# Page-opening arithmetic moved from Pool to the vector engine, and a staging buffer for the scatter offsets with spacing between scatters

A Trainium2 kernel in raw Bass, reviewed for correctness before it was run.

## The reference

~~~python
import numpy as np
import jax
import jax.numpy as jnp
def _softmax(x, axis=-1):
    return jax.nn.softmax(x, axis=axis)
def _gelu(x):
    return jax.nn.gelu(x, approximate=True)
def _silu(x):
    return jax.nn.silu(x)
def _sigmoid(x):
    return jax.nn.sigmoid(x)
def _layernorm(x, axis=-1, eps=1e-05):
    m = jnp.mean(x, axis=axis, keepdims=True)
    v = jnp.var(x, axis=axis, keepdims=True)
    return (x - m) / jnp.sqrt(v + eps)
def _scatter_add(tgt, idx, src, axis=0):
    return tgt.at[idx].add(src)
def _segment_sum(src, seg, n):
    return jax.ops.segment_sum(src, seg, n)
kernel_name = 'mk_adaln_d1_jaxref_r8_812131'
def setup_inputs(seed: int=0):
    np.random.seed(seed)
    _w = jnp.asarray
    def _L0_attn_setup():
        import jax, jax.numpy as jnp
        import numpy as np
        DIM = 128
        HEADS = 16
        HEAD_DIM = DIM // HEADS
        def apply_rope(x):
            B, S, H, D = x.shape
            half = D // 2
            freqs = 1.0 / 10000.0 ** (jnp.arange(half, dtype=jnp.float32) / half)
            pos = jnp.arange(S, dtype=jnp.float32)
            angles = pos[:, None] * freqs[None, :]
            sin = jnp.sin(angles)[None, :, None, :]
            cos = jnp.cos(angles)[None, :, None, :]
            x1, x2 = (x[..., :half], x[..., half:])
            return jnp.concatenate([x1 * cos - x2 * sin, x1 * sin + x2 * cos], axis=-1)
        key = jax.random.key(seed)
        ks = jax.random.split(key, 5)
        x = jax.random.normal(ks[0], (2, 256, DIM), dtype=jnp.float32)
        s = 1.0 / np.sqrt(DIM)
        qkv_w = jax.random.uniform(ks[1], (3 * DIM, DIM), minval=-s, maxval=s, dtype=jnp.float32)
        qkv_b = jax.random.uniform(ks[2], (3 * DIM,), minval=-s, maxval=s, dtype=jnp.float32)
        proj_w = jax.random.uniform(ks[3], (DIM, DIM), minval=-s, maxval=s, dtype=jnp.float32)
        proj_b = jax.random.uniform(ks[4], (DIM,), minval=-s, maxval=s, dtype=jnp.float32)
        return {'x': x, 'qkv_w': qkv_w, 'qkv_b': qkv_b, 'proj_w': proj_w, 'proj_b': proj_b}
    _L0_attn_in = _L0_attn_setup()
    def _L0_ffn_setup():
        import jax, jax.numpy as jnp
        import numpy as np
        NUM_EXPERTS = 160
        TOP_K = 8
        ROUTED_SCALE = 2.5
        HIDDEN = 128
        INTER = 64
        key = jax.random.key(seed)
        ks = jax.random.split(key, 7)
        B, S = (1, 256)
        return {'hidden_states': jax.random.normal(ks[0], (B, S, HIDDEN), dtype=jnp.float32), 'router_w': jax.random.normal(ks[1], (NUM_EXPERTS, HIDDEN), dtype=jnp.float32) * 0.02, 'expert_bias': jnp.zeros((NUM_EXPERTS,), dtype=jnp.float32), 'w_gate': jax.random.normal(ks[2], (NUM_EXPERTS, INTER, HIDDEN), dtype=jnp.float32) * 0.02, 'w_down': jax.random.normal(ks[3], (NUM_EXPERTS, HIDDEN, INTER), dtype=jnp.float32) * 0.02, 'w_gate_shared': jax.random.normal(ks[4], (INTER, HIDDEN), dtype=jnp.float32) * 0.02, 'w_down_shared': jax.random.normal(ks[5], (HIDDEN, INTER), dtype=jnp.float32) * 0.02}
    _L0_ffn_in = _L0_ffn_setup()
    _L0_c = _w((lambda *s: np.random.randn(*s).astype(np.float32) * 0.05)(16, 128))
    _L0_wmod = _w((lambda *s: np.random.randn(*s).astype(np.float32) * 0.05)(128, 6 * 128) * 128 ** (-0.5))
    _d = {'L0_attn_x': _L0_attn_in['x'], 'L0_attn_qkv_w': _L0_attn_in['qkv_w'], 'L0_attn_qkv_b': _L0_attn_in['qkv_b'], 'L0_attn_proj_w': _L0_attn_in['proj_w'], 'L0_attn_proj_b': _L0_attn_in['proj_b'], 'L0_ffn_router_w': _L0_ffn_in['router_w'], 'L0_ffn_expert_bias': _L0_ffn_in['expert_bias'], 'L0_ffn_w_gate': _L0_ffn_in['w_gate'], 'L0_ffn_w_down': _L0_ffn_in['w_down'], 'L0_ffn_w_gate_shared': _L0_ffn_in['w_gate_shared'], 'L0_ffn_w_down_shared': _L0_ffn_in['w_down_shared'], 'L0_c': _L0_c, 'L0_wmod': _L0_wmod}
    _x0 = _d['L0_attn_x']
    _d['L0_attn_x'] = jax.random.normal(jax.random.fold_in(jax.random.key(seed), 1), (16, 512, 128), dtype=_x0.dtype)
    del _x0
    return _d
def reference(L0_attn_x, L0_attn_qkv_w, L0_attn_qkv_b, L0_attn_proj_w, L0_attn_proj_b, L0_ffn_router_w, L0_ffn_expert_bias, L0_ffn_w_gate, L0_ffn_w_down, L0_ffn_w_gate_shared, L0_ffn_w_down_shared, L0_c, L0_wmod):
    def _L0_attn_ref(x, qkv_w, qkv_b, proj_w, proj_b):
        import jax, jax.numpy as jnp
        import numpy as np
        DIM = 128
        HEADS = 16
        HEAD_DIM = DIM // HEADS
        def apply_rope(x):
            B, S, H, D = x.shape
            half = D // 2
            freqs = 1.0 / 10000.0 ** (jnp.arange(half, dtype=jnp.float32) / half)
            pos = jnp.arange(S, dtype=jnp.float32)
            angles = pos[:, None] * freqs[None, :]
            sin = jnp.sin(angles)[None, :, None, :]
            cos = jnp.cos(angles)[None, :, None, :]
            x1, x2 = (x[..., :half], x[..., half:])
            return jnp.concatenate([x1 * cos - x2 * sin, x1 * sin + x2 * cos], axis=-1)
        B, S, D = x.shape
        qkv = x @ qkv_w.T + qkv_b
        q, k, v = jnp.split(qkv, 3, axis=-1)
        q = q.reshape(B, S, HEADS, HEAD_DIM)
        k = k.reshape(B, S, HEADS, HEAD_DIM)
        v = v.reshape(B, S, HEADS, HEAD_DIM)
        q = apply_rope(q)
        k = apply_rope(k)
        scale = 1.0 / np.sqrt(HEAD_DIM)
        attn = jnp.einsum('bqhd,bkhd->bhqk', q, k) * scale
        mask = jnp.triu(jnp.ones((S, S), dtype=bool), k=1)
        attn = jnp.where(mask[None, None], -1000000000.0, attn)
        attn = jax.nn.softmax(attn, axis=-1)
        out = jnp.einsum('bhqk,bkhd->bqhd', attn, v).reshape(B, S, D)
        return out @ proj_w.T + proj_b
    def _L0_ffn_ref(hidden_states, router_w, expert_bias, w_gate, w_down, w_gate_shared, w_down_shared):
        import jax, jax.numpy as jnp
        import numpy as np
        NUM_EXPERTS = 160
        TOP_K = 8
        ROUTED_SCALE = 2.5
        HIDDEN = 128
        INTER = 64
        B, S, H = hidden_states.shape
        x = hidden_states.reshape(-1, H)
        T = x.shape[0]
        logits = x @ router_w.T + expert_bias[None, :]
        probs = jax.nn.sigmoid(logits)
        top_w, top_idx = jax.lax.top_k(probs, TOP_K)
        top_w = top_w / (jnp.sum(top_w, axis=-1, keepdims=True) + 1e-09)
        top_w = top_w * ROUTED_SCALE
        combine = jnp.zeros((T, NUM_EXPERTS), dtype=x.dtype)
        combine = combine.at[jnp.arange(T)[:, None], top_idx].set(top_w)
        h1 = jax.nn.silu(jnp.einsum('th,eih->eti', x, w_gate))
        h1w = h1 * combine.T[:, :, None]
        routed = jnp.einsum('eti,ehi->th', h1w, w_down)
        shared = jax.nn.silu(x @ w_gate_shared.T) @ w_down_shared.T
        return (routed + shared).reshape(B, S, H)
    x = L0_attn_x
    mod = (_silu(L0_c) @ L0_wmod).reshape(L0_c.shape[0], 6, 1, -1)
    sa, ca, ga, sb, cb, gb = (mod[:, 0], mod[:, 1], mod[:, 2], mod[:, 3], mod[:, 4], mod[:, 5])
    ga = (2 * (ga >= 0) - 1) * jnp.maximum(jnp.abs(ga), 0.25)
    gb = (2 * (gb >= 0) - 1) * jnp.maximum(jnp.abs(gb), 0.25)
    h = _layernorm(x, axis=-1) * (1 + ca) + sa
    x = x + ga * _L0_attn_ref(h, L0_attn_qkv_w, L0_attn_qkv_b, L0_attn_proj_w, L0_attn_proj_b)
    h = _layernorm(x, axis=-1) * (1 + cb) + sb
    x = x + gb * _L0_ffn_ref(h, L0_ffn_router_w, L0_ffn_expert_bias, L0_ffn_w_gate, L0_ffn_w_down, L0_ffn_w_gate_shared, L0_ffn_w_down_shared)
    return x
_drawn_inputs = setup_inputs
def setup_inputs(seed=0):
    import zlib
    import numpy as np
    out = dict(_drawn_inputs(seed))
    spreads = {'L0_ffn_expert_bias': (0.0, 0.8)}
    factors = {'L0_attn_qkv_w': 5.559,
     'L0_attn_qkv_b': 6.662,
     'L0_attn_proj_w': 4.401,
     'L0_attn_proj_b': 4.331,
     'L0_ffn_router_w': 8.0,
     'L0_ffn_w_gate': 8.0,
     'L0_ffn_w_down': 8.0,
     'L0_ffn_w_gate_shared': 8.0,
     'L0_ffn_w_down_shared': 8.0,
     'L0_c': 3.022,
     'L0_wmod': 2.897}
    for name, (base, spread) in spreads.items():
        noise = np.random.default_rng([zlib.crc32(name.encode()), seed]).standard_normal(out[name].shape)
        drawn = base * np.exp(spread * noise) if base else spread * noise
        out[name] = jnp.asarray(drawn.astype(out[name].dtype))
    for name, factor in factors.items():
        out[name] = (out[name] * factor).astype(out[name].dtype)
    return out
~~~

## The kernel before

This version passed the check below.

Parts that the change does not touch are left out, as marked.

~~~python
from contextlib import ExitStack
import concourse.bass as bass
import concourse.mybir as mybir
from concourse.alu_op_type import AluOpType as ALU
F32, BF16, I32, U32 = mybir.dt.float32, mybir.dt.bfloat16, mybir.dt.int32, mybir.dt.uint32
ACT = mybir.ActivationFunctionType
AX = mybir.AxisListType
P = 128
NB, S, D = 16, 512, 128
NT = S // P
H, HD = 16, 8
NE, TOPK, INTER = 160, 8, 64
GRP = 4
PAGED = 14
FULL = NB - PAGED
SPAN = S * TOPK // P
NPAGE = NE + PAGED * SPAN
NGRP = NPAGE // GRP
PCOL = -(-PAGED * SPAN // P)
PAIRS = NE // 2
WIDE = 32
NWIDE = NE // WIDE
SLOTS = 8
MAXROW = 48
Q_RUNS = ((0, (0, 0, 0)), (3, (1, 1)), (5, (2,)))
K_RUNS = ((0, (0, 1, 2)), (3, (0, 1)), (5, (0,)))
EPS = 1e-5
SCALE = 1.0 / HD ** 0.5
NEG = -3.0e38
WROW = INTER + D
PACK = GRP * INTER + GRP * D // 2
TAKEN = float(2 ** 18)
TILES = 7
DEEP = 8
AHEAD = 4
SWITCH = 50
LEFT = 20
# ... lines 38 to 65 left out
def build(nc, x, wts, brow, wexp, wpack, wds, const, constb, restb, constd, out):
    with ExitStack() as ctx:
        def sb(name, shape, dt=F32):
            return ctx.enter_context(nc.sbuf_tensor(name, shape, dt))
        def sem(name):
            return ctx.enter_context(nc.semaphore(name))
        qd = nc.dram_tensor("q_stacks", (NB, 2, 64, 8 * S), BF16, kind="Internal").ap()
        kd = nc.dram_tensor("k_stacks", (NB, 2, 64, 8 * S), BF16, kind="Internal").ap()
        pages = nc.dram_tensor("pages", (NPAGE * P, D), F32, kind="Internal").ap()
        results = nc.dram_tensor("results", (NPAGE * P, D), F32, kind="Internal").ap()
        eb_d = nc.dram_tensor("eb_parts", (1, 3 * NE), BF16, kind="Internal").ap()
        ends_d = nc.dram_tensor("page_ends", (1, PAGED * NE), F32, kind="Internal").ap()
        table_d = nc.dram_tensor("page_table", (PCOL * P,), I32, kind="Internal").ap()
# ... lines 79 to 124 left out
        var = sb("var", [P, NT])
        rstd = sb("rstd", [P, NT])
        xn = work[:, 0, :].rearrange("p (t d) -> p t d", d=D)
        hT, rest, full, rot_a, rot_b = (work[:, k, :] for k in range(1, 6))
# ... lines 129 to 135 left out
        onorm = sb("onorm", [P, NT, D])
        on_att = sb("on_att", [P, 2, S])
        onT, att = on_att[:, 0, :], on_att[:, 1, :]
        stat2 = sb("stat2", [P, NT, 6])
        mv2 = sb("mv2", [P, NT, 2])
        var2 = sb("var2", [P, NT])
        rstd2 = sb("rstd2", [P, NT])
        xn2 = sb("xn2", [P, NT, D])
        h2T = sb("h2T", [P, S])
        h2 = sb("h2", [P, NT, D])
        logit = sb("logit", [P, NT, NE])
        free_rows = sb("free_rows", [P, GRP, D])
        logit_cut = on_att[:, :, :].rearrange("p a t -> p (a t)")[:, 0:NT * NE].rearrange("p (t k) -> p t k", k=NE)
        chosen = sb("chosen", [P, NT, NE], BF16)
        v8 = sb("v8", [P, NT, TOPK])
        i8 = sb("i8", [P, NT, TOPK], U32)
        j8 = sb("j8", [P, NT, TOPK], U32)
        hit = sb("hit", [P, NT, TOPK, TOPK])
        pos8 = sb("pos8", [P, NT, TOPK])
        sg = sb("sg", [P, NT, TOPK])
        sg_sum = sb("sg_sum", [P, NT])
        pos_all = sb("pos_all", [P, PAGED, NT * TOPK], U32)
        wts_all = sb("wts_all", [P, PAGED, NT * TOPK])
        step_p = sb("step_p", [P, 2, NE])
        place = xn2[:, :, :].rearrange("p t d -> p (t d)")[:, 0:2 * NE].rearrange("p (t k) -> p t k", k=NE)
        split = on_att[:, :, :].rearrange("p a t -> p (a t)").bitcast(BF16)[:, 0:3 * NT * NE] \
            .rearrange("p (t g k e) -> p t g k e", t=NT, g=NWIDE, k=3)
        page_bc = sb("page_bc", [P, 2, NE])
        rows_deep = sb("rows_deep", [P, 2, 2, NE])
        rows = rows_deep[0:1, :, :, :]
        filled_deep = sb("filled_deep", [P, NE], BF16)
        filled = filled_deep[0:1, :]
        fill = sb("fill", [1, NE])
        total = sb("total", [1, NE])
        newp_i = sb("newp_i", [1, NE], I32)
        newp = sb("newp", [1, NE])
        endp = sb("endp", [1, 2, NE])
        curd = sb("curd", [1, NE])
        opened = sb("opened", [1, NE])
        max_banks = ctx.enter_context(nc.psum_tensor("max_banks", [P, 2, S], F32))
        exp_banks = ctx.enter_context(nc.psum_tensor("exp_banks", [P, 2, S], F32))
        bank = [b[:, i, :] for b in (max_banks, exp_banks) for i in range(2)] + \
            [ctx.enter_context(nc.psum_tensor(f"bank{i}", [P, 512], F32)) for i in range(4, 8)]
        MX, ST, MC, PV, MA, MB = bank[0:2], bank[2:4], bank[4], bank[5], bank[6], bank[7]
        s_w, s_const, s_x, s_zero, s_set, s_zfill, s_rest = (
            sem(n) for n in ("s_w", "s_const", "s_x", "s_zero", "s_set", "s_zfill", "s_rest"))
        s_modd, s_modp, s_moda = sem("s_modd"), sem("s_modp"), sem("s_moda")
        s_eb, s_ebd, s_deep = sem("s_eb"), sem("s_ebd"), sem("s_deep")
        pre_d = Events(sem("pre_d"), ["stats", "aggr", "var", "xn", "q_a", "q_b", "q", "k_a", "k_b", "k"])
        pre_g = Events(sem("pre_g"), ["rstd", "q_rest", "q_3", "k_rest", "k_3"])
        pre_a = Events(sem("pre_a"), ["hT", "q_1", "q_2", "k_1", "v", "k_2"])
        pre_p = Events(sem("pre_p"), ["T", "q_a", "q_b", "k_a", "k_b", "v"])
        s_store = {"q": sem("s_store_q"), "k": sem("s_store_k")}
        s_mxp, s_mxd = sem("s_mxp"), sem("s_mxd")
        fin_d = Events(sem("fin_d"), ["i3", "i2", "i1", "i0", "m1", "rest", "m2", "m3"])
        s_finp, s_fina, s_mstore = sem("s_finp"), sem("s_fina"), sem("s_mstore")
        s_ldm = [sem(f"s_ldm{c}") for c in range(4)]
        s_lde = [sem(f"s_lde{c}") for c in range(4)]
        s_exp, s_exa = sem("s_exp"), sem("s_exa")
        s_pv, s_ov, s_ot, s_rd, s_on, s_vx = (sem(n) for n in ("s_pv", "s_ov", "s_ot", "s_rd", "s_on", "s_vx"))
        post_p = Events(sem("post_p"), ["onT", "proj", "attT", "h2T", "log0", "log1", "cnt", "bc", "z0", "z1", "h2"])
        post_a = Events(sem("post_a"), ["onT", "att", "h2T", "h2T_keep", "log0", "log1", "sig", "bc", "h2"])
        post_d = Events(sem("post_d"), ["x1", "stats", "aggr", "var", "xn", "v8", "i8", "cut", "chosen",
                                        "w1", "w2", "w3", "w4", "w5", "total", "newp_i", "newp", "endp", "curd0", "jump", "filled",
                                        "step0", "zs0", "place0", "pos0", "at0", "step1", "zs1", "place1", "pos1", "at1",
                                        "pos_all", "wts", "same"])
        post_g = Events(sem("post_g"), ["rstd", "taken", "any", "fill", "past", "last", "open", "hit", "four", "two", "wts"])
        full_p = Events(sem("full_p"), ["onT", "proj", "attT", "h2T", "log0", "log1", "cT0", "cT1", "cT2"])
        full_a = Events(sem("full_a"), ["onT", "att", "h2T", "h2T_keep", "log0", "log1", "sig", "exp", "cT0", "cT1", "cT2"])
        full_d = Events(sem("full_d"), ["x1", "stats", "aggr", "var", "xn", "v8", "cut", "chosen", "w1", "w2", "w3", "w4", "w5",
                                        "one", "sig", "comb", "c1", "r1", "c2", "c3"])
        full_g = Events(sem("full_g"), ["rstd"])
        s_scat = sem("s_scat")
        s_ends = sem("s_ends")
        s_tab, s_tabd, s_pos = sem("s_tab"), sem("s_tabd"), sem("s_pos")
        SETDONE = 7
        eb_all = logit[0:1, 0:2, :].rearrange("p t k -> p (t k)").bitcast(BF16)[:, 0:3 * NE]
        eb_cut = [eb_all[:, k * NE:(k + 1) * NE] for k in range(3)]
        eb_left = logit[0:1, 2, :]
        def plain_rows(e, n):
            for w, d in enumerate((qd, kd)):
                e.dma_start(d[bass.ds(n, 1), :, MAXROW:64].rearrange("o a r (g t) -> (r g) (o a) t", t=S),
                            rest_rows[:, w:w + 1, :].broadcast_to([P, 2, S])).then_inc(s_rest, 16)
        setup = [
            {"sp": lambda e: [
                e.dma_start(xr[:, 0:NT, :], x[0].rearrange("(t p) d -> p t d", p=P)).then_inc(s_x, 16),
                e.dma_start(w_all[:, :], wts).then_inc(s_w, 16),
                e.dma_start(c_all[:, :], const).then_inc(s_const, 16),
                e.dma_start(cb_all[:, :], constb).then_inc(s_const, 16),
                e.dma_start(eb_row[:, :], brow).then_inc(s_const, 16),
                e.dma_start(wds_sb[:, :], wds).then_inc(s_const, 16),
                e.dma_start(rest_rows[:, :, :].rearrange("p w t -> p (w t)"), restb).then_inc(s_const, 16),
# ... lines 228 to 230 left out
                e.dma_start(xr[:, NT:2 * NT, :], x[1].rearrange("(t p) d -> p t d", p=P)).then_inc(s_x, 16)]},
            {"pool": lambda e: [
                e.memset(v_ext[:, :, :, :], 0.0).then_inc(s_zero, 1),
                e.wait_ge(s_zero, 1),
# ... lines 235 to 238 left out
             "dve": lambda e: [
                e.memset(mhalf[:, :], -0.5).then_inc(s_set, 1),
                e.memset(ones_f[:, :], 1.0).then_inc(s_set, 1),
                e.memset(zero_row[:, :], 0.0).then_inc(s_set, 1),
                e.memset(fill[:, :], 0.0).then_inc(s_set, 1),
                e.memset(endp[:, 1, :], float(NE)).then_inc(s_set, 1),
                e.memset(free_rows[:, :, :], 0.0).then_inc(s_set, 1)]},
            {"act": lambda e: [e.wait_ge(s_w, 16),
                               e.activation(sig_c[:, :], col["cT"], ACT.Exp, scale=-1.0).then_inc(s_moda, 1)]},
            {"dve": lambda e: [e.wait_ge(s_moda, 1),
# ... lines 249 to 251 left out
                               e.wait_ge(s_modd, 2),
                               e.tensor_tensor(silu_c[:, :], sig_c[:, :], col["cT"], ALU.mult).then_inc(s_modd, 1)]},
            {"pe": lambda e: [e.wait_ge(s_modd, 3),
                              [e.matmul(MB[:, j * NB:(j + 1) * NB], col["wmod"][:, j * D:(j + 1) * D], silu_c[:, :],
# ... lines 256 to 258 left out
            {"dve": lambda e: [
                e.wait_ge(s_modp, 1),
                e.tensor_copy(mod[:, :, :], MB[:, 0:6 * NB].rearrange("p (j n) -> p j n", n=NB)).then_inc(s_modd, 1),
                e.wait_ge(s_modd, 4),
                e.tensor_scalar(gsign[:, :, :], mod[:, 2::3, :], 0.0, 2.0, ALU.is_ge, ALU.mult).then_inc(s_modd, 1),
                e.tensor_scalar(gneg[:, :, :], mod[:, 2::3, :], -1.0, 0.25, ALU.mult, ALU.max).then_inc(s_modd, 1),
                e.wait_ge(s_modd, 6),
                e.tensor_tensor(gabs[:, :, :], mod[:, 2::3, :], gneg[:, :, :], ALU.max).then_inc(s_modd, 1),
                e.wait_ge(s_modd, 7),
                e.scalar_tensor_tensor(out=mod[:, 2::3, :], in0=gsign[:, :, :], scalar=-1.0, in1=gabs[:, :, :],
                                       op0=ALU.add, op1=ALU.mult).then_inc(s_modd, 1),
                e.tensor_scalar(mod[:, 1::3, :], mod[:, 1::3, :], 1.0, None, ALU.add).then_inc(s_modd, 1),
                e.tensor_scalar(bpv[:, :], MB[:, 6 * NB:6 * NB + 1], col["bp"], None, ALU.add).then_inc(s_modd, 1),
                e.wait_ge(s_modd, 10),
                e.tensor_scalar(ga_bp[:, :], mod[:, 2, :], bpv[:, 0:1], None, ALU.mult).then_inc(s_modd, 1)]},
            {"dve": lambda e: [
                e.wait_ge(s_const, 80),
                e.wait_ge(s_deep, 3),
                e.tensor_scalar(rows[:, 0, 1, :], iota_e[0:1, :], float(P), float(P), ALU.mult, ALU.add).then_inc(s_set, 1),
                e.tensor_copy(eb_cut[0], eb_row[:, :]).then_inc(s_eb, 1),
                e.wait_ge(s_eb, 1),
                e.tensor_tensor(eb_left, eb_row[:, :], eb_cut[0], ALU.subtract).then_inc(s_eb, 1),
                e.wait_ge(s_eb, 2),
                e.tensor_copy(eb_cut[1], eb_left).then_inc(s_eb, 1),
                e.wait_ge(s_eb, 3),
                e.tensor_tensor(eb_cut[2], eb_left, eb_cut[1], ALU.subtract).then_inc(s_eb, 1)]},
            {"sp": lambda e: [
                e.wait_ge(s_eb, 4),
# ... lines 287 to 291 left out
        MODDONE = 11
# ... lines 293 to 302 left out
        ZG = 4
        ZN = SPAN // GRP // ZG
# ... lines 305 to 311 left out
        def first_clears():
            return [{"sp": lambda e, z=z: [e.wait_ge(s_set, SETDONE - 1), clear(e, z)]} for z in range(Z0)]
        def clears(n):
            return [{"sp": lambda e, z=z: clear(e, z)} for z in range(zeros(n - 1), zeros(n))]
        def pre(n):
# ... lines 317 to 336 left out
            def norm(e, half):
                if half == 0:
                    pre_g.wait(e, "rstd", n)
                    pre_p.wait(e, "T", n - 1)
                for t in (2 * half, 2 * half + 1):
# ... lines 342 to 434 left out
        UNITS = 10
# ... lines 436 to 439 left out
        MAX_PIECES = (((3, 0),), ((2, 0), (0, 3 * P)), ((1, 0), (1, 2 * P)))
        EXP_PIECES = (((0, 0),), ((1, 0), (3, 3 * P)), ((2, 0), (2, 2 * P)))
# ... lines 442 to 494 left out
        def max_end(n):
# ... lines 496 to 516 left out
            def turn(e):
                fin_d.wait(e, "m3", n)
                pre_a.wait(e, "v", min(n + 1, NB - 1))
                for j in range(3):
                    last = e.transpose(ma_b[0:64, j * P:(j + 1) * P], rmax_part[:, j, :], identb)
# ... lines 522 to 597 left out
        def attend(q):
# ... lines 599 to 628 left out
            def norm(e):
# ... lines 630 to 637 left out
                e.tensor_tensor(onorm[:, :, 32 * c:32 * c + 32].rearrange("p t (g d) -> p t g d", g=4),
                                heads[:, :, :, 0:HD],
                                rden[:, :, :].rearrange("p t (g o) -> p t g o", o=1)
                                .broadcast_to([P, NT, 4, HD]), ALU.mult).then_inc(s_on, 1)
            return [{"act": vx}] + [{"pe": lambda e, j=j: product(e, j)} for j in (0, 1, 3, 2)] \
                + [{"act": take}, {}, {"pe": turn, "dve": norm}]
        LAG = 0
# ... lines 645 to 666 left out
                    if not todo_m:
                        steps.append({"dve": split})
                steps += behind[0:1]
                if ge:
                    units = [exp_unit(q // 4, q % 4 * UNITS + u) for q, u in ge]
                    steps.append({"pe": pair(*units), "act": lambda e, us=units: [u[3](e) for u in us]})
                steps += behind[1:2]
            if i == NB:
                steps += attend(4 * NB - 1)
            return steps
        def scatter(e, n, t, k):
            if t == 0 and k == 0:
                post_d.wait(e, "pos_all", n)
                post_a.wait(e, "h2", n)
                wait(e, s_zfill, 16 * zeros(n))
            e.indirect_dma_start(
                out=pages, in_=h2[:, t, :], in_offset=None,
                out_offset=bass.IndirectOffsetOnAxis(ap=pos_all[:, n, t * TOPK + k:t * TOPK + k + 1], axis=0),
            ).then_inc(s_scat, 16)
        def ends_store(e, n):
            post_d.wait(e, "endp", n)
            e.dma_start(ends_d[:, bass.ds(n * NE, NE)], endp[:, n % 2, :]).then_inc(s_ends, 16)
        def over_rank(a):
            return a[:, :, :].rearrange("p t (k o) -> p t k o", o=1).broadcast_to([P, NT, TOPK, TOPK])
        def over_place(a):
            return a[:, :, :].rearrange("p t (o k) -> p t o k", o=1).broadcast_to([P, NT, TOPK, TOPK])
        def bank_done(e, n):
            if n < PAGED:
                post_a.wait(e, "h2", n)
            else:
                full_a.wait(e, "cT2", n - PAGED)
        def att_done(e, n):
            if n < PAGED:
                post_d.wait(e, "at1", n)
            else:
                full_p.wait(e, "cT2", n - PAGED)
        def logit_done(e, n):
            if n < PAGED:
                post_d.wait(e, "cut", n)
            else:
                full_d.wait(e, "c3", n - PAGED)
# ... lines 708 to 712 left out
        def to_logits(n):
            steps = []
            P_, A_, D_, G_ = (post_p, post_a, post_d, post_g) if n < PAGED else (full_p, full_a, full_d, full_g)
# ... lines 716 to 758 left out
            def norm(e, half):
                if half == 0:
                    G_.wait(e, "rstd", m)
                for t in (2 * half, 2 * half + 1):
                    last = e.tensor_scalar(xn2[:, t, :], xtile(n, t), mv2[:, t, 0:1], rstd2[:, t:t + 1],
# ... lines 764 to 799 left out
        def picks(n):
            P_, A_, D_, G_ = (post_p, post_a, post_d, post_g) if n < PAGED else (full_p, full_a, full_d, full_g)
# ... lines 802 to 816 left out
            def choose(e):
                D_.wait(e, "cut", m)
                post_p.wait(e, "z1", min(n, PAGED) - 1)
                D_.done(e.tensor_scalar(chosen[:, :, :], logit_cut[:, :, :], NEG, None, ALU.is_equal), "chosen")
            def sig(e):
                D_.wait(e, "v8", m)
                post_g.wait(e, "hit", min(n, PAGED) - 1)
                A_.done(e.activation(sg[:, :, :], v8[:, :, :], ACT.Exp, scale=-1.0), "sig")
            def weigh(e):
                A_.wait(e, "sig", m)
                D_.done(e.tensor_scalar(sg[:, :, :], sg[:, :, :], 1.0, None, ALU.add), "w1")
                D_.wait(e, "w1", m)
                D_.done(e.reciprocal(sg[:, :, :], sg[:, :, :]), "w2")
                D_.wait(e, "w2", m)
                D_.done(e.tensor_reduce(sg_sum[:, :], sg[:, :, :], AX.X, ALU.add), "w3")
                D_.wait(e, "w3", m)
                D_.done(e.tensor_scalar(sg_sum[:, :], sg_sum[:, :], 1e-9, None, ALU.add), "w4")
                D_.wait(e, "w4", m)
                D_.done(e.reciprocal(sg_sum[:, :], sg_sum[:, :]), "w5")
            return top, cut, choose, sig, weigh
        def post(n):
            steps = to_logits(n)
            P_, A_, D_, G_ = post_p, post_a, post_d, post_g
# ... lines 840 to 854 left out
            steps.append({"dve": choose})
            steps.append({"pe": count, "act": sig, "dve": weigh})
            now, then = n % 2, (n + 1) % 2
            paging = (
                ("total", lambda e: e.tensor_tensor(total[:, :], fill[:, :], MB[0:1, 0:NE], ALU.add)),
                ("newp_i", lambda e: e.tensor_scalar(newp_i[:, :], total[:, :], -0.5 - P / 2, 1.0 / P, ALU.add, ALU.mult)),
                ("newp", lambda e: e.tensor_scalar(newp[:, :], newp_i[:, :], 0.0, None, ALU.max)),
                ("endp", lambda e: e.tensor_tensor_scan(endp[:, now, :], newp[:, :], zero_row[:, :],
                                                        endp[:, then, NE - 1:NE], ALU.add, ALU.add)),
                ("curd0", lambda e: e.tensor_tensor(curd[:, :], endp[:, now, :], newp[:, :], ALU.subtract)),
                ("jump", lambda e: e.scalar_tensor_tensor(out=rows[:, now, 0, :], in0=curd[:, :], scalar=float(P),
                                                          in1=rows[:, now, 1, :], op0=ALU.mult, op1=ALU.subtract)),
                ("filled", lambda e: e.tensor_scalar(filled[:, :], fill[:, :], -float(P), None, ALU.add)))
            any_row = eb_row[:, :]
            opening = (
                ("taken", lambda e: e.tensor_scalar(opened[:, :], newp[:, :], float(P), None, ALU.mult)),
                ("any", lambda e: e.tensor_scalar(any_row, newp[:, :], 1.0, None, ALU.min)),
                ("fill", lambda e: e.tensor_tensor(fill[:, :], total[:, :], opened[:, :], ALU.subtract)),
                ("past", lambda e: e.tensor_tensor(opened[:, :], rows[:, now, 0, :], opened[:, :], ALU.add)),
                ("last", lambda e: e.tensor_tensor(opened[:, :], opened[:, :], any_row, ALU.mult)),
                ("open", lambda e: e.tensor_tensor(rows[:, then, 1, :], rows[:, now, 1, :], opened[:, :], ALU.add)))
            def page_op(e, k):
                name, f = paging[k]
                if k == 0:
                    P_.wait(e, "cnt", n)
                    G_.wait(e, "open", n - 1)
                    if n == 0:
                        e.wait_ge(s_set, SETDONE)
                elif name != "filled":
                    D_.wait(e, paging[k - 1][0], n)
                if name == "endp":
                    wait(e, s_ends, 16 * n)
                if name == "filled":
                    P_.wait(e, "z1", n - 1)
                D_.done(f(e), name)
            def open_pages(e):
                D_.wait(e, "filled", n)
                for k, (name, f) in enumerate(opening):
                    if k > 1:
                        G_.wait(e, opening[k - 1][0], n)
                    G_.done(f(e), name)
            def spread(e):
                D_.wait(e, "filled", n)
                P_.done(e.matmul(MB[:, 0:2 * NE], ones_f[:, :], rows_deep[:, now, :, :].rearrange("p a k -> p (a k)"),
                                 start=True, stop=True), "bc")
            def spread_keep(e):
                P_.wait(e, "bc", n)
                D_.wait(e, "place1", n - 1)
                A_.done(e.activation(page_bc[:, :, :].rearrange("p a k -> p (a k)"), MB[:, 0:2 * NE],
                                     ACT.Identity), "bc")
            for k in range(0, len(paging), 3):
                steps.append({"dve": lambda e, k=k: [page_op(e, kk) for kk in range(k, min(k + 3, len(paging)))]})
            steps.append({"pe": spread, "act": spread_keep, "pool": open_pages, "sp": lambda e: ends_store(e, n)})
            for half in range(2):
                def rank(e, half=half):
                    if half == 0:
                        A_.wait(e, "bc", n)
                    else:
                        D_.wait(e, "zs0", n)
                    for k in range(2):
                        dst = MB[:, k * NE:(k + 1) * NE]
                        e.matmul(dst, onesb, filled_deep[:, :], start=True, stop=False)
                        for t in range(2 * half + k):
                            e.matmul(dst, onesb, chosen[:, t, :], start=False, stop=False)
                        last = e.matmul(dst, upper, chosen[:, 2 * half + k, :], start=False, stop=True)
                    P_.done(last, f"z{half}")
                def where(e, half=half):
# ... lines 922 to 924 left out
                    A_.wait(e, "bc", n)
                    D_.done(e.scalar_tensor_tensor(out=step_p[:, :, :], in0=z, scalar=TAKEN, in1=wide[0],
                                                   op0=ALU.is_ge, op1=ALU.mult), f"step{half}")
                    if half == 1:
                        D_.wait(e, "at0", n)
# ... lines 930 to 932 left out
                def pick(e, half=half):
                    D_.wait(e, f"place{half}", n)
                    for k in range(2):
                        last = e.max(pos8[:, 2 * half + k, :], place[:, k, :])
                    D_.done(last, f"pos{half}")
                steps.append({"pe": rank, "dve": where})
                def pick_at(e, half=half):
                    D_.wait(e, f"pos{half}", n)
                    for k in range(2):
                        last = e.max_index(j8[:, 2 * half + k, :], pos8[:, 2 * half + k, :], place[:, k, :])
                    D_.done(last, f"at{half}")
                steps.append({"dve": pick})
                steps.append({"dve": pick_at})
            def back(e):
                D_.wait(e, "zs1", n)
                for t in range(NT):
                    last = e.transpose(MB[:, t * P:(t + 1) * P], h2T[:, t * P:(t + 1) * P], ident)
                P_.done(last, "h2")
            def back_keep(e):
                P_.wait(e, "h2", n)
                wait(e, s_scat, 16 * NT * TOPK * n)
                A_.done(e.activation(h2[:, :, :], MB[:, :].rearrange("p (t d) -> p t d", d=D), ACT.Identity), "h2")
            steps.append({"pe": back, "act": back_keep})
            def keep(e):
                D_.wait(e, "pos1", n)
                D_.done(e.tensor_scalar(pos_all[:, bass.ds(n, 1), :].rearrange("p o k -> p (o k)"),
                                        pos8[:, :, :].rearrange("p t k -> p (t k)"), -TAKEN, None, ALU.add), "pos_all")
                D_.done(e.scalar_tensor_tensor(out=sg[:, :, :], in0=sg[:, :, :], scalar=2.5,
                    in1=sg_sum[:, :].rearrange("p (t o) -> p t o", o=1).broadcast_to([P, NT, TOPK]),
                    op0=ALU.mult, op1=ALU.mult), "wts")
                G_.wait(e, "hit", n - 1)
                G_.wait(e, "wts", n - 1)
                D_.wait(e, "at1", n)
                D_.done(e.tensor_tensor(hit[:, :, :, :], over_rank(j8), over_place(i8), ALU.is_equal), "same")
            def same(e):
                D_.wait(e, "same", n)
                G_.done(e.tensor_tensor(hit[:, :, :, :], hit[:, :, :, :], over_place(sg), ALU.mult), "hit")
                G_.wait(e, "hit", n)
                flat = hit[:, :, :, :].rearrange("p t k r -> p (t k) r")
                G_.done(e.tensor_tensor(flat[:, :, 0:4], flat[:, :, 0:4], flat[:, :, 4:8], ALU.add), "four")
                G_.wait(e, "four", n)
                G_.done(e.tensor_tensor(flat[:, :, 0:2], flat[:, :, 0:2], flat[:, :, 2:4], ALU.add), "two")
                G_.wait(e, "two", n)
                G_.done(e.tensor_tensor(wts_all[:, bass.ds(n, 1), :].rearrange("p o (k c) -> p (o k) c", c=1),
                                        flat[:, :, 0:1], flat[:, :, 1:2], ALU.add), "wts")
            steps.append({"dve": keep, "pool": same})
            return steps
        def weights_of(n):
# ... lines 981 to 994 left out
            def combine_weights(e):
                full_d.wait(e, "w5", m)
                full_d.wait(e, "sig", m)
                for t in range(NT):
# ... lines 999 to 1087 left out
        SH_UP, SH_DOWN = bank[5], [bank[6], bank[5]]
        def shared():
            up_steps, down_steps = [], []
            for m in range(NB // 2):
# ... lines 1092 to 1107 left out
                def scale(e, m=m, b=b):
# ... lines 1109 to 1112 left out
                    for half in range(2):
                        rows_ = slice(64 * half, 64 * half + 64)
                        last = e.tensor_tensor(wds_g[b][rows_, :], wds_sb[rows_, :], gb(2 * m + half)[rows_, :], ALU.mult)
                    last.then_inc(s_shw, 1)
                def down(e, m=m, b=b):
# ... lines 1118 to 1129 left out
                                        SH_DOWN[half][:, :].rearrange("p (t d) -> p t d", d=D), ALU.add) \
                         .then_inc(s_shx, 1)
                up_steps.append({"pe": up, "act": act, "dve": scale})
                down_steps.append({"pe": down, "dve": add})
            return [st for m in range(NB // 2) for st in (up_steps[m], down_steps[m])]
        HALF, SHARE, AHEAD1 = 17, 18, 8
        PRE_AT = (0.021, 0.061, 0.15, 0.207, 0.274, 0.36, 0.422, 0.474, 0.481, 0.553, 0.611, 0.636, 0.688, 0.751)
        PRE_LATE = (0.017, 0.031, 0.035, 0.035, 0.033, 0.069, 0.03, 0.035, 0.042, 0.023, 0.035, 0.027, 0.027, 0.049)
        FIRST_AT = (0.535, 0.548, 0.573, 0.646, 0.668, 0.721, 0.723, 0.729, 0.776, 0.796, 0.85, 0.851, 0.859, 0.909,
                    0.91, 0.939, 0.964)
        FIRST_LATE = (0.005, 0.016, 0.021, 0.009, 0.025, 0.025, 0.004, 0.024, 0.016, 0.026, 0.002, 0.027, 0.018,
                      0.042, 0.008, 0.016, 0.017)
        SECOND_AT = (0.018, 0.059, 0.101, 0.175, 0.175, 0.19, 0.236, 0.261, 0.265, 0.305, 0.405, 0.444, 0.49)
        SECOND_LATE = (0.018, 0.008, 0.054, 0.018, 0.023, 0.024, 0.014, 0.03, 0.031, 0.033, 0.027, 0.018,
                       0.031)
        def turn_a(i):
            streams = []
            if i >= -1:
                streams.append((core(i), 0.0, 0.98, 0.95))
            if 0 <= i < NB:
                _, end_turn, end_keep, end_store = max_end(i)
                streams.append(([{"pe": end_turn, "act": end_keep, "sp": end_store}], 0.015, 0.015))
                streams.append((exp_loads(i, (0,)), 0.03, 0.03))
                streams.append((exp_loads(i, (1,)), 0.28, 0.28))
                streams.append((exp_loads(i, (2,)), 0.53, 0.53))
                streams.append((exp_loads(i, (3,)), 0.78, 0.78))
# ... lines 1156 to 1161 left out
            if -2 < i < NB - 2:
                streams.append(([{"sp": lambda e: plain_rows(e, i + 2)}], 0.05, 0.05))
            if i == -2:
                streams.append((pre(0)[3:], 0.0, 0.52, 0.6))
# ... lines 1166 to 1200 left out
        HALFD = DEEP // 2
        BASE = [UNITS * S * h for h in range(2)]
# ... lines 1203 to 1215 left out
        TABDONE = 2 * PCOL + 2
        def table():
# ... lines 1218 to 1238 left out
            def expert(e):
                e.wait_ge(s_tabd, 2 * PCOL)
                e.scalar_tensor_tensor(out=small[:, 2, :], in0=small[:, 1, :], scalar=-float(NE),
                                       in1=small[:, 0, :], op0=ALU.mult, op1=ALU.add).then_inc(s_tabd, 1)
                e.wait_ge(s_tabd, 2 * PCOL + 1)
                e.tensor_scalar(table_i[:, :], small[:, 2, :], float(P), float((NE - 1) * P), ALU.mult, ALU.min) \
# ... lines 1245 to 1255 left out
        TX, GT, YP = bank[0:2], bank[2], bank[3:5]
        FIRST, SPREAD = 30, 32
# ... lines 1258 to 1270 left out
        def b_load(e, k):
# ... lines 1272 to 1279 left out
            for g in range(4):
                G = 4 * k + g
# ... lines 1282 to 1390 left out
        def weigh(e, T):
            n, t, i = T // NT, T % NT, T % TILES
            weights = wts_all[:, bass.ds(n, 1), t * TOPK:(t + 1) * TOPK].rearrange("p o (k c) -> p (o k) c", c=1)
            e.wait_ge(s_gt[i], 16 * TOPK * (T // TILES + 1))
            sum_d.done(e.tensor_tensor(y8[:, i, :, :], y8[:, i, :, :], weights.broadcast_to([P, TOPK, D]), ALU.mult), "mul")
        def combine(e, T):
# ... lines 1397 to 1416 left out
        FG, FC, FO = bank[5], bank[6], bank[7]
# ... lines 1418 to 1423 left out
        def full_load(e, v):
            if v == 0:
                full_p.wait(e, "cT2", FULL - 1)
                e.wait_ge(s_scat, 16 * NT * TOPK * PAGED)
            wait(e, s_dd, 2 * (v - 4) + 2)
            first = v % (PAIRS // 2) * P
            e.dma_start(fw[v % 4], wpack[first:first + P, :]).then_inc(s_dw[v % 4], 16)
        def full_unit(u):
# ... lines 1432 to 1453 left out
            def scale(e):
                e.wait_ge(s_da, u + 1)
                e.wait_ge(s_dc, u + 1)
                wait(e, s_dd, u - 1)
                e.tensor_tensor(f_hw[u % 2], f_h[u % 2], FC[:, :], ALU.mult).then_inc(s_dm, 1)
            def down(e):
                e.wait_ge(s_dm, u + 1)
# ... lines 1461 to 1475 left out
        def full_end(m):
# ... lines 1477 to 1480 left out
            def turn(e):
                e.wait_ge(s_ua, m + 1)
                e.wait_ge(s_da, min((m + 1) * PAIRS + 1, FULL * PAIRS))
                for t in range(NT):
                    last = e.transpose(FG[:, t * P:(t + 1) * P], f_out[:, t * P:(t + 1) * P], ident)
# ... lines 1486 to 1508 left out
        OPEN, LASTG = SPREAD + 31, NGRP + 2
# ... lines 1510 to 1543 left out
        TAIL = beat_of["group", NGRP + 2] + 2
# ... lines 1545 to 1549 left out
        def matmuls_at(e, beat):
            kind, k = on_pe[beat // 2]
            if kind == "group":
                if beat % 2 == 0 or k >= NGRP:
                    e.wait_ge(s_Y, min(k - 1, NGRP))
                else:
                    e.wait_ge(s_T, k + 1)
# ... lines 1557 to 1573 left out
        def experts(e, name):
            if name == "sp":
                for h in range(2):
                    e.wait_ge(s_pv, 4 * NB - 1 + h)
                    if h == 0:
                        e.wait_ge(s_scat, 16 * NT * TOPK * PAGED)
                    for G in range(HALFD * h, HALFD * (h + 1)):
                        rows_in(e, G)
# ... lines 1582 to 1589 left out
            if name in ("pe", "dve", "act"):
                for kind, k in order[at["group", FIRST]:]:
                    if kind == "group":
                        run(name, e, [b_step(k)])
                        run(name, e, shared_at.get(k, []))
                        if k == SPREAD and name == "dve":
                            post_g.wait(e, "wts", PAGED - 1)
                            spread_rows(e)
                    elif kind == "unit":
# ... lines 1599 to 1620 left out
def kernel(L0_attn_x, L0_attn_qkv_w, L0_attn_qkv_b, L0_attn_proj_w, L0_attn_proj_b, L0_ffn_router_w,
# ... lines 1622 to 1649 left out
    const = np.concatenate([cos, sin, np.eye(P), np.tile(np.arange(NE), (P, 1)), page_no], axis=1).astype(np.float32)
    r, c = np.arange(P)[:, None], np.arange(P)[None, :]
    pick_lo = np.tile(np.eye(P // 2, P), (2, 1))
# ... lines 1653 to 1660 left out
    constd = np.tile(np.arange(WIDE)[:, None, None] == pick[None], (3, 1, 1)).reshape(3 * WIDE, -1).astype(ml_dtypes.bfloat16)
    constb = np.concatenate([np.eye(P), (r < c) + TAKEN * (r == c), np.ones((P, P)), pick_lo, np.roll(pick_lo, P // 2, axis=1), np.tile(late, (2, 1)),
                             np.roll(np.tile(late, (2, 1)), P // 2, axis=1)], axis=1).astype(ml_dtypes.bfloat16)
# ... lines 1664 to 1667 left out
    ins = [nc.dram_tensor(k, v.shape, mybir.dt.from_np(v.dtype), kind="ExternalInput").ap()
           for k, v in arrays.items()]
    out = nc.dram_tensor("out", (NB, S, D), F32, kind="ExternalOutput").ap()
# ... lines 1671 to 1673 left out
~~~

## The change

The change takes the short chain that opens new pages for each image off Pool and appends it to the vector engine's paging chain, folding six small Pool operations into four vector operations. Each image's scatter offsets are also written to a small fixed buffer, `pos_s`, from which the indirect DMAs read, while `pos_all` keeps the full history for the later gathers. A small memset after every scatter spaces the descriptor work on Pool. The `post_d` event list and the schedule tables `SECOND_AT` and `SECOND_LATE` grow to fit the extra step.

~~~diff
--- before.py
+++ after.py
@@ -144,8 +144,9 @@
         h2T = sb("h2T", [P, S])
         h2 = sb("h2", [P, NT, D])
         logit = sb("logit", [P, NT, NE])
         free_rows = sb("free_rows", [P, GRP, D])
+        pause = sb("pause", [P, 64])
         logit_cut = on_att[:, :, :].rearrange("p a t -> p (a t)")[:, 0:NT * NE].rearrange("p (t k) -> p t k", k=NE)
         chosen = sb("chosen", [P, NT, NE], BF16)
         v8 = sb("v8", [P, NT, TOPK])
         i8 = sb("i8", [P, NT, TOPK], U32)
@@ -153,8 +154,9 @@
         hit = sb("hit", [P, NT, TOPK, TOPK])
         pos8 = sb("pos8", [P, NT, TOPK])
         sg = sb("sg", [P, NT, TOPK])
         sg_sum = sb("sg_sum", [P, NT])
+        pos_s = sb("pos_s", [P, NT * TOPK], U32)
         pos_all = sb("pos_all", [P, PAGED, NT * TOPK], U32)
         wts_all = sb("wts_all", [P, PAGED, NT * TOPK])
         step_p = sb("step_p", [P, 2, NE])
         place = xn2[:, :, :].rearrange("p t d -> p (t d)")[:, 0:2 * NE].rearrange("p (t k) -> p t k", k=NE)
@@ -170,9 +172,8 @@
         newp_i = sb("newp_i", [1, NE], I32)
         newp = sb("newp", [1, NE])
         endp = sb("endp", [1, 2, NE])
         curd = sb("curd", [1, NE])
-        opened = sb("opened", [1, NE])
         max_banks = ctx.enter_context(nc.psum_tensor("max_banks", [P, 2, S], F32))
         exp_banks = ctx.enter_context(nc.psum_tensor("exp_banks", [P, 2, S], F32))
         bank = [b[:, i, :] for b in (max_banks, exp_banks) for i in range(2)] + \
             [ctx.enter_context(nc.psum_tensor(f"bank{i}", [P, 512], F32)) for i in range(4, 8)]
@@ -195,12 +196,13 @@
         s_pv, s_ov, s_ot, s_rd, s_on, s_vx = (sem(n) for n in ("s_pv", "s_ov", "s_ot", "s_rd", "s_on", "s_vx"))
         post_p = Events(sem("post_p"), ["onT", "proj", "attT", "h2T", "log0", "log1", "cnt", "bc", "z0", "z1", "h2"])
         post_a = Events(sem("post_a"), ["onT", "att", "h2T", "h2T_keep", "log0", "log1", "sig", "bc", "h2"])
         post_d = Events(sem("post_d"), ["x1", "stats", "aggr", "var", "xn", "v8", "i8", "cut", "chosen",
-                                        "w1", "w2", "w3", "w4", "w5", "total", "newp_i", "newp", "endp", "curd0", "jump", "filled",
+                                        "w1", "w2", "w3", "w4", "w5", "total", "newp_i", "newp", "endp", "curd0", "jump", "filled", "fill",
+                                        "curd1", "curd2", "open",
                                         "step0", "zs0", "place0", "pos0", "at0", "step1", "zs1", "place1", "pos1", "at1",
-                                        "pos_all", "wts", "same"])
-        post_g = Events(sem("post_g"), ["rstd", "taken", "any", "fill", "past", "last", "open", "hit", "four", "two", "wts"])
+                                        "pos_s", "pos_all", "wts", "same"])
+        post_g = Events(sem("post_g"), ["rstd", "hit", "four", "two", "wts"])
         full_p = Events(sem("full_p"), ["onT", "proj", "attT", "h2T", "log0", "log1", "cT0", "cT1", "cT2"])
         full_a = Events(sem("full_a"), ["onT", "att", "h2T", "h2T_keep", "log0", "log1", "sig", "exp", "cT0", "cT1", "cT2"])
         full_d = Events(sem("full_d"), ["x1", "stats", "aggr", "var", "xn", "v8", "cut", "chosen", "w1", "w2", "w3", "w4", "w5",
                                         "one", "sig", "comb", "c1", "r1", "c2", "c3"])
@@ -675,15 +677,16 @@
                 steps += attend(4 * NB - 1)
             return steps
         def scatter(e, n, t, k):
             if t == 0 and k == 0:
-                post_d.wait(e, "pos_all", n)
+                post_d.wait(e, "pos_s", n)
                 post_a.wait(e, "h2", n)
                 wait(e, s_zfill, 16 * zeros(n))
             e.indirect_dma_start(
                 out=pages, in_=h2[:, t, :], in_offset=None,
-                out_offset=bass.IndirectOffsetOnAxis(ap=pos_all[:, n, t * TOPK + k:t * TOPK + k + 1], axis=0),
+                out_offset=bass.IndirectOffsetOnAxis(ap=pos_s[:, t * TOPK + k:t * TOPK + k + 1], axis=0),
             ).then_inc(s_scat, 16)
+            e.memset(pause[:, :], 0.0)
         def ends_store(e, n):
             post_d.wait(e, "endp", n)
             e.dma_start(ends_d[:, bass.ds(n * NE, NE)], endp[:, n % 2, :]).then_inc(s_ends, 16)
         def over_rank(a):
@@ -863,37 +866,30 @@
                                                         endp[:, then, NE - 1:NE], ALU.add, ALU.add)),
                 ("curd0", lambda e: e.tensor_tensor(curd[:, :], endp[:, now, :], newp[:, :], ALU.subtract)),
                 ("jump", lambda e: e.scalar_tensor_tensor(out=rows[:, now, 0, :], in0=curd[:, :], scalar=float(P),
                                                           in1=rows[:, now, 1, :], op0=ALU.mult, op1=ALU.subtract)),
-                ("filled", lambda e: e.tensor_scalar(filled[:, :], fill[:, :], -float(P), None, ALU.add)))
-            any_row = eb_row[:, :]
-            opening = (
-                ("taken", lambda e: e.tensor_scalar(opened[:, :], newp[:, :], float(P), None, ALU.mult)),
-                ("any", lambda e: e.tensor_scalar(any_row, newp[:, :], 1.0, None, ALU.min)),
-                ("fill", lambda e: e.tensor_tensor(fill[:, :], total[:, :], opened[:, :], ALU.subtract)),
-                ("past", lambda e: e.tensor_tensor(opened[:, :], rows[:, now, 0, :], opened[:, :], ALU.add)),
-                ("last", lambda e: e.tensor_tensor(opened[:, :], opened[:, :], any_row, ALU.mult)),
-                ("open", lambda e: e.tensor_tensor(rows[:, then, 1, :], rows[:, now, 1, :], opened[:, :], ALU.add)))
+                ("filled", lambda e: e.tensor_scalar(filled[:, :], fill[:, :], -float(P), None, ALU.add)),
+                ("fill", lambda e: e.scalar_tensor_tensor(out=fill[:, :], in0=newp[:, :], scalar=-float(P),
+                                                          in1=total[:, :], op0=ALU.mult, op1=ALU.add)),
+                ("curd1", lambda e: e.scalar_tensor_tensor(out=curd[:, :], in0=endp[:, now, :], scalar=float(P),
+                                                           in1=rows[:, now, 1, :], op0=ALU.mult, op1=ALU.subtract)),
+                ("curd2", lambda e: e.scalar_tensor_tensor(out=curd[:, :], in0=newp[:, :], scalar=0.0, in1=curd[:, :],
+                                                           op0=ALU.is_gt, op1=ALU.mult)),
+                ("open", lambda e: e.tensor_tensor(rows[:, then, 1, :], rows[:, now, 1, :], curd[:, :], ALU.add)))
             def page_op(e, k):
                 name, f = paging[k]
                 if k == 0:
                     P_.wait(e, "cnt", n)
-                    G_.wait(e, "open", n - 1)
                     if n == 0:
                         e.wait_ge(s_set, SETDONE)
                 elif name != "filled":
                     D_.wait(e, paging[k - 1][0], n)
                 if name == "endp":
                     wait(e, s_ends, 16 * n)
+                    D_.wait(e, "curd1", n - 1)
                 if name == "filled":
                     P_.wait(e, "z1", n - 1)
                 D_.done(f(e), name)
-            def open_pages(e):
-                D_.wait(e, "filled", n)
-                for k, (name, f) in enumerate(opening):
-                    if k > 1:
-                        G_.wait(e, opening[k - 1][0], n)
-                    G_.done(f(e), name)
             def spread(e):
                 D_.wait(e, "filled", n)
                 P_.done(e.matmul(MB[:, 0:2 * NE], ones_f[:, :], rows_deep[:, now, :, :].rearrange("p a k -> p (a k)"),
                                  start=True, stop=True), "bc")
@@ -903,9 +899,9 @@
                 A_.done(e.activation(page_bc[:, :, :].rearrange("p a k -> p (a k)"), MB[:, 0:2 * NE],
                                      ACT.Identity), "bc")
             for k in range(0, len(paging), 3):
                 steps.append({"dve": lambda e, k=k: [page_op(e, kk) for kk in range(k, min(k + 3, len(paging)))]})
-            steps.append({"pe": spread, "act": spread_keep, "pool": open_pages, "sp": lambda e: ends_store(e, n)})
+            steps.append({"pe": spread, "act": spread_keep, "sp": lambda e: ends_store(e, n)})
             for half in range(2):
                 def rank(e, half=half):
                     if half == 0:
                         A_.wait(e, "bc", n)
@@ -954,8 +950,10 @@
                 A_.done(e.activation(h2[:, :, :], MB[:, :].rearrange("p (t d) -> p t d", d=D), ACT.Identity), "h2")
             steps.append({"pe": back, "act": back_keep})
             def keep(e):
                 D_.wait(e, "pos1", n)
+                wait(e, s_scat, 16 * NT * TOPK * n)
+                D_.done(e.tensor_scalar(pos_s[:, :], pos8[:, :, :].rearrange("p t k -> p (t k)"), -TAKEN, None, ALU.add), "pos_s")
                 D_.done(e.tensor_scalar(pos_all[:, bass.ds(n, 1), :].rearrange("p o k -> p (o k)"),
                                         pos8[:, :, :].rearrange("p t k -> p (t k)"), -TAKEN, None, ALU.add), "pos_all")
                 D_.done(e.scalar_tensor_tensor(out=sg[:, :, :], in0=sg[:, :, :], scalar=2.5,
                     in1=sg_sum[:, :].rearrange("p (t o) -> p t o", o=1).broadcast_to([P, NT, TOPK]),
@@ -1138,10 +1136,10 @@
         FIRST_AT = (0.535, 0.548, 0.573, 0.646, 0.668, 0.721, 0.723, 0.729, 0.776, 0.796, 0.85, 0.851, 0.859, 0.909,
                     0.91, 0.939, 0.964)
         FIRST_LATE = (0.005, 0.016, 0.021, 0.009, 0.025, 0.025, 0.004, 0.024, 0.016, 0.026, 0.002, 0.027, 0.018,
                       0.042, 0.008, 0.016, 0.017)
-        SECOND_AT = (0.018, 0.059, 0.101, 0.175, 0.175, 0.19, 0.236, 0.261, 0.265, 0.305, 0.405, 0.444, 0.49)
-        SECOND_LATE = (0.018, 0.008, 0.054, 0.018, 0.023, 0.024, 0.014, 0.03, 0.031, 0.033, 0.027, 0.018,
+        SECOND_AT = (0.018, 0.059, 0.101, 0.175, 0.175, 0.175, 0.19, 0.236, 0.261, 0.265, 0.305, 0.405, 0.444, 0.49)
+        SECOND_LATE = (0.018, 0.008, 0.054, 0.018, 0.001, 0.023, 0.024, 0.014, 0.03, 0.031, 0.033, 0.027, 0.018,
                        0.031)
         def turn_a(i):
             streams = []
             if i >= -1:
~~~

## The check

The check is the build for the chip, then a run in the instruction-level simulator with its race detector on. The run must end, and the outputs must be finite and agree with the reference within bounds. The ways it can end:

A. it passes
B. a data race: two accesses to the same memory (SBUF, PSUM or DRAM) that nothing orders, a PSUM bank conflict among them
C. a semaphore race: a wait that different increments can meet, or an increment or clear that is not ordered with a wait and can change what the wait sees
D. deadlock or hang: instructions wait on each other for ever, whether the build finds the cycle, the simulator stops, or the run times out
E. NaN or inf turns up in an output or on the way
F. wrong values: finite, but they differ from the reference by more than the check allows
G. a read of memory that was never written or still holds another tile's data, or an access out of bounds
H. the build refuses the kernel: no space, an operand or instruction that the hardware rules do not allow, or a check of the builder such as low-precision accumulation
I. the chip stops the program with an error

## The review, before the run

**Event order.** `paging` now emits total, newp_i, newp, endp, curd0, jump, filled, fill, curd1, curd2, open. `post_d` lists the same eleven names in that order. `keep` emits pos_s, pos_all, wts, same, again as listed. `post_g` keeps only rstd, hit, four, two, wts, and the visible waits on its removed names are gone.

**Arithmetic.**
- The old `past` was `rows[now,0] + newp*P`. With `jump = (endp-newp)*P - rows[now,1]`, that equals `endp*P - rows[now,1]`, which is `curd1`.
- `curd2` multiplies by `newp > 0`. This equals `min(newp, 1)` for a non-negative integer.
- `fill = -P*newp + total` is unchanged. Values stay below about 608*128 = 77,824, which is exact in fp32.

**Hazards in the chain.**
- Every step except `filled` waits on its predecessor. `fill` therefore overwrites only after `filled` has read it, and `curd1` overwrites `curd` only after `jump`.
- `total(n)` lost its wait on `open` of n-1. It still waits on "cnt" of n, and the count matmul needs "chosen" of n. That `post_d` value lies above every event of n-1, so `fill` and `rows[then]` are settled.
- `open(n)` writes `rows[then,1]`, last read by the spread matmul of n-1. `P_.wait(e, "z1", n - 1)` before `filled` covers that read.
- `spread(n)` reads `rows_deep[:, now]`, which is disjoint from the bytes `open(n)` writes. Its wait on "filled" of n also covers `open` of n-1.
- The "curd1" wait of n-1 before `endp` is redundant but satisfiable.

**`pos_s`.**
- The scatter waits on "pos_s" of n. The rewrite waits on `16 * NT * TOPK * n`, which is 512 per image and matches 32 DMAs of 16.
- Scatters of n cannot issue before `pos_s(n)`, so later increments cannot meet that wait.
- ACT's `back_keep` already makes the same wait one step earlier. One way the vector wait could add a cycle is a scatter of n-1 that sits behind Pool's `same(n)`. The merge code is not shown, but such a placement would already have stalled ACT for a long stretch.

**Schedule.**
- Eleven operations in threes make four steps instead of three. `SECOND_AT` and `SECOND_LATE` both grow from 13 to 14 at the matching place.
- The new pair is (0.175, 0.001), beside (0.175, 0.018) for the step before it. If the merge sorted vector work by the plain sum, 0.176 would precede 0.193. `curd2` would then wait for a `curd1` queued behind it, an order that cannot work.
- `FIRST_AT` plus `FIRST_LATE` is already non-monotone, for example 0.909+0.042 before 0.91+0.008. This suggests that stream order is preserved or that the late value does not move a single-engine step, but it does not prove it.

**`pause`.** `e.memset(pause[:, :], 0.0)` runs 448 times into the same bytes with no increment and no wait. Nobody reads it. Each write repeats the same instruction on the same engine and partitions, so each Q7 core rewrites its own slice in order. The Trainium skill's GPSIMD Engine Reference warns about reading partitions written by another core, and that does not occur here. The doubt is whether the detector demands a semaphore even for a same-engine write after write. The setup does wait between `v_ext` writes on Pool.

**Space and legality.** The change adds 256 + 128 bytes per partition and removes 640. Operands of the new vector operations start on partition 0. `pos_s` is U32, like `pos_all`.

**Least trust.** The unsynchronised `pause` memset comes first, then the 0.001 entry in the schedule. Both look more likely harmless than not.

A 52%, B 26%, C 2%, D 13%, E 1%, F 3%, G 1%, H 2%, I 0%

Forecast: A

## The result

The version failed with a data race.

~~~text
RaceCondition: Single-core race (core 0)
WRITE(pause) without proper synchronization with prior op WRITE(pause) which is Pool instruction #40, but this WRITE is only synchronized with Pool instructions through #37.
Prior Instruction I-5121 :  PL Memset out=[dt.float32@pause_set:[[64, 128], [1, 64]]] mode=Const constant=0 
Current Instruction I-5126 :  PL Memset out=[dt.float32@pause_set:[[64, 128], [1, 64]]] mode=Const constant=0 
~~~

## The repair

A later version passed the same check. Against the failing version:

~~~diff
--- before.py
+++ after.py
@@ -202,18 +202,19 @@
                                         "step0", "zs0", "place0", "pos0", "at0", "step1", "zs1", "place1", "pos1", "at1",
                                         "pos_s", "pos_all", "wts", "same"])
         post_g = Events(sem("post_g"), ["rstd", "hit", "four", "two", "wts"])
         full_p = Events(sem("full_p"), ["onT", "proj", "attT", "h2T", "log0", "log1", "cT0", "cT1", "cT2"])
         full_a = Events(sem("full_a"), ["onT", "att", "h2T", "h2T_keep", "log0", "log1", "sig", "exp", "cT0", "cT1", "cT2"])
         full_d = Events(sem("full_d"), ["x1", "stats", "aggr", "var", "xn", "v8", "cut", "chosen", "w1", "w2", "w3", "w4", "w5",
                                         "one", "sig", "comb", "c1", "r1", "c2", "c3"])
         full_g = Events(sem("full_g"), ["rstd"])
         s_scat = sem("s_scat")
+        s_pause = sem("s_pause")
         s_ends = sem("s_ends")
         s_tab, s_tabd, s_pos = sem("s_tab"), sem("s_tabd"), sem("s_pos")
         SETDONE = 7
         eb_all = logit[0:1, 0:2, :].rearrange("p t k -> p (t k)").bitcast(BF16)[:, 0:3 * NE]
         eb_cut = [eb_all[:, k * NE:(k + 1) * NE] for k in range(3)]
         eb_left = logit[0:1, 2, :]
         def plain_rows(e, n):
             for w, d in enumerate((qd, kd)):
                 e.dma_start(d[bass.ds(n, 1), :, MAXROW:64].rearrange("o a r (g t) -> (r g) (o a) t", t=S),
@@ -679,19 +680,20 @@
         def scatter(e, n, t, k):
             if t == 0 and k == 0:
                 post_d.wait(e, "pos_s", n)
                 post_a.wait(e, "h2", n)
                 wait(e, s_zfill, 16 * zeros(n))
             e.indirect_dma_start(
                 out=pages, in_=h2[:, t, :], in_offset=None,
                 out_offset=bass.IndirectOffsetOnAxis(ap=pos_s[:, t * TOPK + k:t * TOPK + k + 1], axis=0),
             ).then_inc(s_scat, 16)
-            e.memset(pause[:, :], 0.0)
+            wait(e, s_pause, n * NT * TOPK + t * TOPK + k)
+            e.memset(pause[:, :], 0.0).then_inc(s_pause, 1)
         def ends_store(e, n):
             post_d.wait(e, "endp", n)
             e.dma_start(ends_d[:, bass.ds(n * NE, NE)], endp[:, n % 2, :]).then_inc(s_ends, 16)
         def over_rank(a):
             return a[:, :, :].rearrange("p t (k o) -> p t k o", o=1).broadcast_to([P, NT, TOPK, TOPK])
         def over_place(a):
             return a[:, :, :].rearrange("p t (o k) -> p t o k", o=1).broadcast_to([P, NT, TOPK, TOPK])
         def bank_done(e, n):
             if n < PAGED:
~~~

## Which parts matter

Each of these was run through the same check:

- only the part of the repair at lines 211 to 211 (from `s_ends = sem("s_ends")`) of the failing version: failed with a data race, as before

## Why

**The fault.** `scatter` gained one line after each indirect DMA: `e.memset(pause[:, :], 0.0)`. It writes the same 64 floats on all 128 partitions every time. It carries no `then_inc` of its own. No wait before the later of the two reported memsets covered the earlier one.

The only waits in `scatter` stand under `if t == 0 and k == 0:` and name "pos_s", "h2" and `s_zfill`. None of them counts a Pool memset. The scatter's own `then_inc(s_scat, 16)` counts the DMA, not the memset.

`NT` is 4, `TOPK` is 8 and `PAGED` is 14, so the function is written for 32 calls per image and 448 in all. Each call writes `pause` again, so successive memsets write the same bytes, and within an image nothing in `scatter` orders one after another.

**The message.** Both sides are Pool memsets of `pause_set` with the same pattern and the same constant. The earlier write is Pool instruction #40. When the later one runs, the semaphores prove Pool complete only through #37. Program order on Pool did not satisfy the detector here: 40 lies beyond 37 and the write is refused. Which calls of `scatter` the two are, and which instruction is #37, cannot be counted from the lines shown.

**The repair.** It has three lines:
- `s_pause = sem("s_pause")` declares a semaphore;
- `wait(e, s_pause, n * NT * TOPK + t * TOPK + k)` waits before the memset;
- `.then_inc(s_pause, 1)` on the memset records its completion.

The wait value is the number of memsets before this one in (n, t, k) order: 0 for the first, 1 for the next, 32 for the first of image 1, 447 for the last. Each memset therefore starts only after every earlier one has signalled completion. The arithmetic needs the calls to come in that order, and the passing run supports that they do.

The run of the declaration alone failed as before, so the work is done by the wait and the increment. They need each other: a wait above 0 without the increment could never be met, and an increment without the wait would leave the writes unordered (neither was run alone).

This is a real ordering, not a way to quiet the checker: the second write cannot overlap the first.

**What has nothing to do with it.** The paging chain moved to the vector engine, the removed Pool steps, `pos_s` and its wait on `s_scat`, and the longer `SECOND_AT` and `SECOND_LATE` are unchanged in the passing version.

**Not settled.** Whether the memset achieves any useful spacing is not shown. Dropping the memset would also remove the pair of writes (not run). Later, different faults in the failing version are excluded only because the repaired one passes.

## On a chip

Probably only the checker objects. By the Trainium skill's GPSIMD Engine Reference, consecutive Pool instructions are no barrier between cores, but each core serves its own 16 partitions, and here every write puts the same zero in the same bytes, which nothing in the shown code reads. No chip run is shown, so this is an inference from that page and the code.

## The review in hindsight

The review named the place and chose another letter. It put "The unsynchronised `pause` memset" first under least trust, asked "whether the detector demands a semaphore even for a same-engine write after write", gave B 26%, and forecast A.

What went wrong is the weight put on "each Q7 core rewrites its own slice in order". That argues that the bytes end up right. The check asks whether a semaphore orders the two writes, and the review had already noted that the memset has "no increment and no wait".

The code pointed to an answer to the open question. `same`, also on Pool, writes `hit` and then puts `G_.wait(e, "hit", n)` before the next Pool operation on it. The removed `open_pages` waited on its own predecessor for every step after the second, and the first two steps wrote different tiles. On the vector engine `curd2` waits for `curd1`, which writes the same `curd`. Shown Pool and vector accesses that depend on an earlier instruction of the same engine are fenced again and again; the new memset is not. (The accumulating matmuls in `rank` have no waits between them, so the habit is not shown for the tensor engine.)

The misordering feared from the 0.001 schedule entry did not occur: the passing version keeps it.

## What to carry to other kernels

Treat every filler or delay instruction on Pool or the vector engine as a real write: if it repeats on one buffer, check that a wait or an explicit drain orders each write after the one before, even on the same engine, with the same value and with no reader. This check's race detector did not take program order on Pool as an ordering, so harmless bytes do not close the question. When a new instruction that rewrites a buffer has neither an increment nor a wait in a kernel that fences other hazards on that engine, count that difference as a likely first failure.
